# A change to a kernel

A Trainium2 kernel in raw Bass. Each change is traced through the code before it is run; then its result is given, and at the end why.

## The inputs

From the reference program:

~~~python
kernel_name = 'mk_seq_preln_d1_jaxref_r8_f879c2'
~~~

The reference program's inputs, by name, type and shape:

~~~text
L0_attn_x: float32 [8, 512, 128]
L0_attn_w_qkv: float32 [384, 128]
L0_attn_w_proj: float32 [128, 128]
L0_attn_q_norm_w: float32 [8]
L0_attn_k_norm_w: float32 [8]
L0_ffn_signatures_raw: float32 [64, 128]
L0_ffn_knot_values: float32 [8]
L0_ffn_temperature: float32 [1]
L0_ffn_compress_w1: float32 [128, 32]
L0_ffn_compress_b1: float32 [32]
L0_ffn_compress_w2: float32 [32, 2]
L0_ffn_compress_b2: float32 [2]
L0_ffn_spline_w1: float32 [64, 2, 16]
L0_ffn_spline_b1: float32 [64, 16]
L0_ffn_spline_w2: float32 [64, 16, 1]
L0_ffn_spline_b2: float32 [64, 1]
L0_ffn_directions: float32 [64, 128]
L0_ffn_norm_gamma: float32 [128]
L0_ffn_norm_beta: float32 [128]
L0_ffn_output_scale: float32 [1]
~~~

## The kernel

This version passes the check below. Parts that the changes do not touch are left out, as marked.

~~~python
from contextlib import ExitStack
import numpy as np
import concourse.bass as bass
from concourse import mybir
F32 = mybir.dt.float32
BF16 = mybir.dt.bfloat16
ALU = mybir.AluOpType
ACT = mybir.ActivationFunctionType
AX = mybir.AxisListType
P = 128
B, T, D = 8, 512, 128
H, HD = 16, 8
TT = T // P
NT = B * TT
NQ = H // 4
# ... lines 16 to 20 left out
SLOTS = 5
SW = 1024
VW = 32
# ... lines 24 to 29 stand in the diff
THETA = 32.0
# ... lines 31 to 34 left out
C_ID = 0
C_MASK = C_ID + P
C_COS = C_MASK + P
C_SIN = C_COS + TT * HD
C_STEP = C_SIN + TT * HD
C_J = C_STEP + KNOTS
C_PREF = C_J + KNOTS
# ... lines 42 to 44 left out
V_KW = V_QW + HD
V_KNOT = V_KW + HD
V_TEMP = V_KNOT + KNOTS
V_B1 = V_TEMP + 1
# ... lines 49 to 61 left out
def build(nc, x_d, wqkv_d, wproj_d, sig_d, cw1_d, tab_d, vec_d, const_d, out_d):
    with ExitStack() as ctx:
        def sb(name, shape, dt=F32):
            return ctx.enter_context(nc.sbuf_tensor(name, shape, dt))
        def psum(name, shape):
            return ctx.enter_context(nc.psum_tensor(name, shape, F32))
        def sem(name):
# ... lines 69 to 76 stand in the diff
        wproj = sb("wproj", [P, D])
        wsc = sb("wsc", [P, NSC])
        sig = sb("sig", [P, NTILE])
        sg = sb("sg", [P, 3, NTILE])
        csum = sb("csum", [P, 2, NCL])
# ... lines 82 to 88 stand in the diff
        xn = sb("xn", [P, TT, D])
        xnT = sb("xnT", [P, T])
        zqk = sb("zqk", [P, TT, 2 * D])
# ... lines 92 to 98 stand in the diff
        stq = sb("stq", [P, NQ, 2, T], BF16)
        stk = sb("stk", [P, NQ, 2, T], BF16)
        vaug = sb("vaug", [P, TT, H, VW])
        pt = sb("pt", [P, 2, SLOTS * SW])
# ... lines 103 to 114 stand in the diff
        wabs = sb("wabs", [P, 4])
# ... lines 116 to 118 left out
        nparts = sb("nparts", [P, TT * 4, NP])
# ... lines 120 to 126 stand in the diff
        mvc = sb("mvc", [P, NT, 2])
        lnrc = sb("lnrc", [P, 6, NT])
        psS = psum("psS", [P, 2, SW])
        psO = psum("psO", [P, 2, 512])
        psA = psum("psA", [P, 512])
        psC = psum("psC", [P, 512])
        scratch = nc.dram_tensor("stacks", [B, 2, H, 6, HD, T], BF16, kind="Internal").ap()
        (const_in, w_in, x0_in, x1_in, xr_in, out_done, scr_done,
         wsc_ready, rope_ready, zeros_ready,
# ... lines 136 to 146 stand in the diff
            "wsc_ready rope_ready zeros_ready "
# ... lines 148 to 181 stand in the diff
        ident = const[:, C_ID:C_ID + P]
        eps_ln = const[:, C_EPS:C_EPS + 1]
# ... lines 184 to 193 stand in the diff
            far = eng.value_load(beyond[0:1, 0:1], min_val=0, max_val=1)
            with eng.If(far > 0):
                main(True)
# ... lines 197 to 203 stand in the diff
        def _(sp):
            sp.dma_start(const[:, :], const_d).then_inc(const_in, 16)
            sp.dma_start(xs[:, 0], x_d[0].rearrange("(t p) d -> p t d", p=P)).then_inc(x0_in, 16)
            sp.dma_start(vec[:, :], vec_d.broadcast_to([P, NVEC])).then_inc(w_in, 16)
            sp.dma_start(wqkv[:, :], wqkv_d).then_inc(w_in, 16)
            sp.dma_start(xs[:, 1], x_d[1].rearrange("(t p) d -> p t d", p=P)).then_inc(x1_in, 16)
# ... lines 210 to 216 stand in the diff
                for qk, rows in enumerate((Q_PARTS, K_PARTS)):
                    sp.wait_ge(parts_done, i * 2 + (qk + 1))
                    for r in range(6):
                        sp.dma_start(scratch[i, qk, :, r], parts[:, qk, rows[r], :]).then_inc(scr_done, 16)
# ... lines 221 to 237 left out
            def body(b):
                k = place(b)
                if k < B - 1:
                    load_stacks(b + 1)
                if k < B - 2:
                    store_parts(b + 2)
# ... lines 244 to 251 left out
        def _(pe):
            def transposes(dst, srcs):
                for t, s in enumerate(srcs):
                    ins = nc.tensor.transpose(dst[:, t * P:(t + 1) * P], s, ident)
                return ins
# ... lines 257 to 263 left out
            def project(i, t):
                if t == 0:
                    pe.wait_ge(xnT_done, i + 1)
                else:
                    pe.wait_ge(z_copied, i * TT + t)
                nc.tensor.matmul(psA[:, 0:3 * D], xnT[:, t * P:(t + 1) * P], wqkv[:, :],
                                 start=True, stop=True).then_inc(z_done, 1)
            def qk_transposed(i, qk):
# ... lines 272 to 277 stand in the diff
                    pe.wait_ge(rest_done, 2 * i + 1)
                transposes(psA, [qkr[:, t, qk, :] for t in range(TT)]).then_inc(kt_done, 1)
            def maxima(b, j):
# ... lines 281 to 284 left out
                for e in range(4 * TT):
# ... lines 286 to 289 left out
                    bank = psS[:, j % 2, (e % 2) * 512:(e % 2) * 512 + 512]
# ... lines 291 to 337 left out
            def quad_transposed(b, j, free, value):
# ... lines 339 to 342 left out
                transposes(psC, [oT[:, j % 2, t * P:(t + 1) * P] for t in range(TT)]).then_inc(ot_done, 1)
            def heads_transposed(i):
                pe.wait_ge(on_done, (i + 1) * NQ)
                transposes(psC, [on[:, t, :] for t in range(TT)]).then_inc(op_done, 1)
# ... lines 347 to 353 stand in the diff
                pe.wait_ge(xf1_ready, i + 1)
                pe.wait_ge(free, value)
                transposes(psC, [xf1[:, t, :] for t in range(TT)]).then_inc(xt_done, 1)
# ... lines 357 to 365 stand in the diff
                    j = s // SLOTS
# ... lines 367 to 375 left out
                        scores(b + 1, jj, s % SLOTS)
# ... lines 377 to 406 stand in the diff
                            quad_transposed(b, 2, sc_copied, b)
# ... lines 408 to 414 stand in the diff
                    project(i, t)
# ... lines 416 to 421 left out
            def main(exact):
                if exact:
                    maxima(0, 0)
                for s in range(SLOTS):
# ... lines 426 to 448 stand in the diff
            def rsqrt_start(out, tmp, in_, scale, eps, log_sem, done_sem, i):
                nc.scalar.activation(tmp, in_, ACT.Ln, bias=eps, scale=scale).then_inc(log_sem, 1)
# ... lines 451 to 461 left out
            def copy_projected(i, t):
# ... lines 463 to 470 stand in the diff
                if s == 0 and later(b * NQ + j, 2):
# ... lines 472 to 477 stand in the diff
                for c in range(4):
# ... lines 479 to 481 left out
            def body(b, exact):
                k = place(b)
                for s in range(NQ * SLOTS):
                    j = s // SLOTS
                    jj = (j + 1) % NQ
                    if exact and s % SLOTS == 0:
                        if j < NQ - 1 and k < B:
                            load_shift(b, jj)
                        elif j == NQ - 1 and k < B - 1:
                            load_shift(b + 1, jj)
                    if j < NQ - 1 and k < B:
                        exponentials(b, jj, s % SLOTS)
# ... lines 494 to 514 stand in the diff
                copy_projected(0, t)
# ... lines 516 to 521 left out
            def main(exact):
                if exact:
                    load_shift(0, 0)
                for s in range(SLOTS):
# ... lines 526 to 548 stand in the diff
                rsqrt_start(lnrc[:, 1, c], lnrc[:, 0, c], mvc[:, c, 1], 1.0, eps_ln, ln3, r03, k)
        @block.vector
        def _(dve):
# ... lines 552 to 558 stand in the diff
                    ins.then_inc(prep_dve, 1)
                    dve.wait_ge(prep_dve, n[0])
# ... lines 561 to 590 left out
                half = HD // 2
                for qk in range(2):
# ... lines 593 to 596 left out
                    ins = ncv.tensor_tensor(swt[:, :, qk, half:HD], sin[:, :, half:HD],
# ... lines 598 to 674 left out
            def split(i, qk):
                dve.wait_ge(kt_done, 2 * i + (qk + 1))
                if qk == 0 and later(i, 1):
                    dve.wait_ge(scr_done, 12 * 16 * i)
                    dve.wait_ge(parts_done, 2 * i)
                ncv.tensor_copy(parts[:, qk, 0, :], psA[:, :]).then_inc(p1_done, 1)
                dve.wait_ge(p1_done, 2 * i + (qk + 1))
                ncv.tensor_tensor(rest[:, qk, :], psA[:, :], parts[:, qk, 0, :], ALU.subtract).then_inc(rest_done, 1)
                dve.wait_ge(rest_done, 2 * i + (qk + 1))
                ncv.tensor_copy(parts[:, qk, 1, :], rest[:, qk, :]).then_inc(p2_done, 1)
            def maxima(b, j):
                n = b * NQ + j
                for e in range(4 * TT):
# ... lines 688 to 691 left out
                    ncv.tensor_reduce(nmax[:, 0, qb * 4 + c:qb * 4 + c + 1],
                                      psS[:, j % 2, (e % 2) * 512:(e % 2) * 512 + (qb + 1) * P],
                                      axis=AX.X, op=ALU.max, negate=True).then_inc(smax_read, 1)
# ... lines 695 to 697 left out
                for r in range(NP):
                    if r < NP - 1:
# ... lines 700 to 702 left out
                        dst = nmax[:, 1, :] if r == 0 else nparts[:, :, 2]
                        ins = ncv.tensor_tensor(dst, nmax[:, r, :], nmax_b[:, r, :], ALU.subtract)
# ... lines 705 to 711 left out
            def copy_quad(b, j):
                n = b * NQ + j
                dve.wait_ge(pv_done, n + 1)
                if later(n, 2):
                    dve.wait_ge(ot_done, n - 1)
                ncv.tensor_copy(oT[:, j % 2, :], psO[:, j % 2, :]).then_inc(o_copied, 1)
            def normalise(b, j):
                n = b * NQ + j
                dve.wait_ge(ot_done, n + 1)
                o = psC[:, :].rearrange("p (t c w) -> p t c w", t=TT, w=VW)
                ncv.reciprocal(rec[:, :, :], o[:, :, :, HD]).then_inc(rec_done, 1)
                dve.wait_ge(rec_done, n + 1)
                if j == 0 and later(b, 1):
                    dve.wait_ge(op_done, b)
                ncv.tensor_tensor(on[:, :, 32 * j:32 * j + 32].rearrange("p t (c d) -> p t c d", d=HD),
                                  o[:, :, :, 0:HD], rec[:, :, :].unsqueeze(3).broadcast_to([P, TT, 4, HD]),
                                  ALU.mult).then_inc(on_done, 1)
# ... lines 729 to 732 left out
            def norm2_stats(i):
                dve.wait_ge(x1_done, i + 1)
                carry()
                stats(xs[:, i], st6b, mvb, stat2, mv2, i)
            def norm2(i):
# ... lines 738 to 743 left out
                for t in range(TT):
                    ins = ncv.tensor_scalar(xf1[:, t, :], xs[:, i, t, :], mvb[:, t, 0:1], lnrb[:, 4, t:t + 1],
                                            ALU.subtract, ALU.mult)
# ... lines 747 to 754 stand in the diff
                    j = s // SLOTS
                    jj = (j + 1) % NQ
                    if exact and s % SLOTS == 0:
                        if j < NQ - 1 and k < B:
# ... lines 759 to 789 stand in the diff
                    if s == 14:
# ... lines 791 to 794 left out
                    if s == 15 and k < B:
                        copy_quad(b, 2)
# ... lines 797 to 811 stand in the diff
            prepare()
# ... lines 813 to 837 left out
            def link(ins):
# ... lines 839 to 877 stand in the diff
            link(ncv.tensor_tensor(comp[:, :, :], comp[:, :, :],
# ... lines 879 to 906 stand in the diff
                    ins = ncv.bn_stats(st6c[:, t, :], xff[:, t, :])
# ... lines 908 to 931 left out
        def _(pool):
            ncg = nc.gpsimd
            one = const[:, C_J + 1:C_J + 2].unsqueeze(1)
# ... lines 935 to 941 left out
            def rotate_sin(i):
# ... lines 943 to 945 left out
                half = HD // 2
                for a, c in ((0, half), (half, 0)):
                    ins = ncg.tensor_tensor(b4[:, :, :, a:a + half], z4[:, :, :, c:c + half],
                                            sw[:, :, :, a:a + half].broadcast_to([P, 2 * TT, H, half]), ALU.mult)
                ins.then_inc(rope_b, 1)
            def split(i, qk):
                n = 2 * i + (qk + 1)
                pool.wait_ge(p2_done, n)
                ncg.tensor_tensor(parts[:, qk, 2, :], rest[:, qk, :], parts[:, qk, 1, :], ALU.subtract)\
                   .then_inc(parts_done, 1)
# ... lines 956 to 967 stand in the diff
            def body(b):
# ... lines 969 to 987 stand in the diff
                rotate_sin(i)
# ... lines 989 to 1021 stand in the diff
# ... lines 1022 to 1067 left out
~~~

## The check

Each version is built for the chip and then run in the instruction-level simulator with its race detector on. The run must end, and the outputs must be finite and agree with the reference within bounds. A version can fail by a data race, a semaphore race, a deadlock, NaN or inf, wrong values, a read of memory that it has not written, or a refusal by the build. The simulator fills memory that was never written with NaN and refuses most reads of bytes that still belong to an earlier tile.

## Change 1, to the kernel above

~~~diff
--- before.py
+++ after.py
@@ -24,6 +24,8 @@
 NTILE, TPC, NCL = 64, 8, 8
 GRID, COMP, KNOTS = 16, 32, 8
 NSC = NCL + NTILE + COMP
+NG = TT * NCL
+LINKS = 23
 TABW = 4 * GRID + 1 + D
 EPS_LN, EPS_RMS = 1e-5, 1e-6
 SCALE = HD ** -0.5
@@ -69,8 +71,8 @@
             return ctx.enter_context(nc.semaphore(name))
         xs = sb("xs", [P, B, TT, D])
         xf = sb("xf", [P, B, TT, D])
-        sc = sb("sc", [P, NT, NSC])
-        vtok = sb("vtok", [P, B, TT, D])
+        sc = sb("sc", [P, TT, NSC])
+        vtok = sb("vtok", [P, 2, TT, D])
         const = sb("const", [P, NCONST])
         vec = sb("vec", [P, NVEC])
         wqkv = sb("wqkv", [P, 3 * D])
@@ -82,7 +84,7 @@
         cwt = sb("cwt", [P, TT, 2, HD])
         swt = sb("swt", [P, TT, 2, HD])
         wsq = sb("wsq", [P, 2, HD])
-        tab = sb("tab", [NTILE, TABW])
+        tab = sb("tab", [P, TABW])
         st6 = sb("st6", [P, TT, 6])
         mv = sb("mv", [P, TT, 2])
         lnr = sb("lnr", [P, 6, TT])
@@ -92,7 +94,6 @@
         sq = sb("sq", [P, TT, 2 * D])
         rr = sb("rr", [P, 6, TT * 2 * H])
         zn = sb("zn", [P, TT, 2 * D])
-        rb = sb("rb", [P, TT, 2 * D])
         qkr = sb("qkr", [P, TT, 2, D])
         parts = sb("parts", [P, 2, NP, T], BF16)
         rest = sb("rest", [P, 2, T])
@@ -103,12 +104,21 @@
         oT = sb("oT", [P, 2, T])
         rec = sb("rec", [P, TT, 4])
         on = sb("on", [P, TT, D])
-        onT = sb("onT", [P, T])
+        turned = sb("turned", [P, T])
         st6b = sb("st6b", [P, TT, 6])
         mvb = sb("mvb", [P, TT, 2])
         lnrb = sb("lnrb", [P, 6, TT])
         xf1 = sb("xf1", [P, TT, D])
-        xfT = sb("xfT", [P, T])
+        got = sb("got", [P, B, TT, TABW])
+        hid = sb("hid", [P, B, TT, COMP])
+        ex, u7, gate, eq, pref, hot_c, sel, hot_t = (
+            sb(n, [P, NG]) for n in "ex u7 gate eq pref hot_c sel hot_t".split())
+        step = sb("step", [P, NG, KNOTS])
+        cell = sb("cell", [P, NG, KNOTS - 1])
+        line = sb("line", [P, NG, KNOTS - 1])
+        best = sb("best", [P, TT])
+        hot = sb("hot", [P, TT, NTILE])
+        hotT = sb("hotT", [P, 2 * P])
         gap = sb("gap", [P, 1])
         ident_b = sb("ident_b", [P, P], BF16)
         mask_b = sb("mask_b", [P, P], BF16)
@@ -120,7 +130,6 @@
         shift = sb("shift", [4 * NP, T], BF16)
         nrt = sb("nrt", [P, 2])
         dk = sb("dk", [P, KNOTS - 1])
-        top = sb("top", [P, NT])
         comp = sb("comp", [P, 2, NT])
         mag = sb("mag", [P, NT])
         st6c = sb("st6c", [P, NT, 6])
@@ -136,11 +145,11 @@
          stat1, mv1, ln1, r01, nw1, xn_ready, t1_done, xnT_done, z_done, z_copied, sq_done,
          ss_done, lnq, rq0, nwq, rq_done, zn_done, rope_a, rope_b, qkr_done,
          kt_done, p1_done, rest_done, p2_done, parts_done,
-         s_ready, exp_done, masks_ready, v_ready, pv_done, o_copied, ot_done, rec_done, on_done,
+         s_ready, exp_done, masks_ready, v_moved, v_ready, pv_done, o_copied, ot_done, rec_done, on_done,
          op_done, onT_done, pr_done, x1_done,
          stat2, mv2, ln2, r02, nw2, xf1_ready, xf_stored, xt_done, xfT_done, sc_done, sc_copied,
          beyond_ready, smax_ready, smax_read, nmax_step, nmax_ready, shift_ps, shift_ready, shift_in,
-         prep_dve, tail_dve, tail_pool, ex_done, u7_ready, line_ready, sel_ready, hot_ready, hot_done,
+         prep_dve, tail_dve, tail_pool, ex_done, gate_step, u7_ready, line_step, line_ready, sel_ready, hot_ready, hot_done,
          hotT_ready, got_done, got_copied, hid_ready, gelu_done, prod_ready, cpre_ready, tanh_done,
          stat3, mv3, ln3, r03, nw3, yn_ready, ygb_ready, out_ready) = [sem(n) for n in (
             "const_in w_in x0_in x1_in xr_in out_done scr_done "
@@ -148,34 +157,23 @@
             "stat1 mv1 ln1 r01 nw1 xn_ready t1_done xnT_done z_done z_copied sq_done "
             "ss_done lnq rq0 nwq rq_done zn_done rope_a rope_b qkr_done "
             "kt_done p1_done rest_done p2_done parts_done "
-            "s_ready exp_done masks_ready v_ready pv_done o_copied ot_done rec_done on_done "
+            "s_ready exp_done masks_ready v_moved v_ready pv_done o_copied ot_done rec_done on_done "
             "op_done onT_done pr_done x1_done "
             "stat2 mv2 ln2 r02 nw2 xf1_ready xf_stored xt_done xfT_done sc_done sc_copied "
             "beyond_ready smax_ready smax_read nmax_step nmax_ready shift_ps shift_ready shift_in "
-            "prep_dve tail_dve tail_pool ex_done u7_ready line_ready sel_ready hot_ready hot_done "
+            "prep_dve tail_dve tail_pool ex_done gate_step u7_ready line_step line_ready sel_ready hot_ready hot_done "
             "hotT_ready got_done got_copied hid_ready gelu_done prod_ready cpre_ready tanh_done "
             "stat3 mv3 ln3 r03 nw3 yn_ready ygb_ready out_ready").split()]
         stack_in = [sem(f"stack_in{j}") for j in range(NQ)]
-        NG = NT * NCL
-        ptf = pt[:, :, :].rearrange("p a n -> p (a n)")
-        got = ptf[:, 0:NT * TABW].rearrange("p (t n) -> p t n", n=TABW)
-        step = ptf[:, 0:NG * KNOTS].rearrange("p (g k) -> p g k", k=KNOTS)
-        cell = ptf[:, 2048:2048 + NG * (KNOTS - 1)].rearrange("p (g k) -> p g k", k=KNOTS - 1)
-        line = ptf[:, 4096:4096 + NG * (KNOTS - 1)].rearrange("p (g k) -> p g k", k=KNOTS - 1)
-        hot = ptf[:, 8192:8192 + NT * NTILE].rearrange("p (t n) -> p t n", n=NTILE)
-        hotT = vtok[:, :, :, :].rearrange("p b t d -> p (b t d)")[0:NTILE, :]
-        zf = zqk[:, :, :].rearrange("p t d -> p (t d)")
-        sf = sq[:, :, :].rearrange("p t d -> p (t d)")
-        ex, u7, gate, eq = (zf[:, n * NG:(n + 1) * NG] for n in range(4))
-        pref, hot_c, sel, hot_t = (sf[:, n * NG:(n + 1) * NG] for n in range(4))
-        hid = zn[:, :, :].rearrange("p t (a n) -> p (t a) n", n=COMP)
-        prod0 = rb[:, :, :].rearrange("p t (a n) -> p (t a) n", n=COMP)
+        hidf = hid[:, :, :, :].rearrange("p b t n -> p (b t) n")
+        gotf = got[:, :, :, :].rearrange("p b t n -> p (b t) n")
+        prod0 = zn[:, :, :].rearrange("p t (a n) -> p (t a) n", n=COMP)
         prod1 = qkr[:, :, :, :].rearrange("p t k (a n) -> p (t k a) n", n=COMP)
         m01 = rest[:, :, :].rearrange("p a (t n) -> p a t n", n=GRID)
         xsf = xs[:, :, :, :].rearrange("p b t d -> p (b t) d")
         xff = xf[:, :, :, :].rearrange("p b t d -> p (b t) d")
         z4 = zn[:, :, :].rearrange("p t (k h d) -> p (t k) h d", k=2, h=H)
-        b4 = rb[:, :, :].rearrange("p t (k h d) -> p (t k) h d", k=2, h=H)
+        b4 = sq[:, :, :].rearrange("p t (k h d) -> p (t k) h d", k=2, h=H)
         q4 = qkr[:, :, :, :].rearrange("p t k (h d) -> p (t k) h d", h=H)
         cw = cwt[:, :, :, :].rearrange("p t k d -> p (t k) d").unsqueeze(2)
         sw = swt[:, :, :, :].rearrange("p t k d -> p (t k) d").unsqueeze(2)
@@ -184,10 +182,11 @@
         eps_rms = const[:, C_EPS + 1:C_EPS + 2]
         block = ctx.enter_context(nc.Block())
         def over_batches(eng, body):
-            body(0)
-            with eng.Fori(1, B - 3) as b:
+            for b in range(2):
                 body(b)
-            for b in range(B - 3, B + 1):
+            with eng.Fori(2, B - 3) as b:
+                body(b)
+            for b in range(B - 3, B + 2):
                 body(b)
         def either(eng, main):
             eng.wait_ge(beyond_ready, 1)
@@ -197,7 +196,7 @@
             with eng.Else():
                 main(False)
         def place(b):
-            return b if isinstance(b, int) else 1
+            return b if isinstance(b, int) else 2
         def later(i, n):
             return i >= n if isinstance(i, int) else True
         @block.sync
@@ -210,7 +209,8 @@
             sp.dma_start(sig[:, :], sig_d).then_inc(w_in, 16)
             sp.dma_start(wproj[:, :], wproj_d).then_inc(w_in, 16)
             sp.dma_start(wsc[:, NCL + NTILE:NSC], cw1_d).then_inc(w_in, 16)
-            sp.dma_start(tab[:, :], tab_d).then_inc(w_in, 16)
+            sp.dma_start(tab[0:NTILE, :], tab_d).then_inc(w_in, 16)
+            sp.dma_start(tab[NTILE:P, :], tab_d).then_inc(w_in, 16)
             for i in range(2, B):
                 sp.dma_start(xs[:, i], x_d[i].rearrange("(t p) d -> p t d", p=P)).then_inc(xr_in, 16)
             def store_parts(i):
@@ -272,6 +272,8 @@
                 if qk == 0:
                     pe.wait_ge(qkr_done, i + 1)
                     pe.wait_ge(z_copied, (i + 1 if later(i, 1) else 2) * TT)
+                    if later(i, 4):
+                        pe.wait_ge(got_copied, 2 * i - 6)
                     if isinstance(i, int) and i == 1:
                         pe.wait_ge(rest_done, 2)
                 else:
@@ -347,7 +349,7 @@
             def output_projection(i):
                 pe.wait_ge(onT_done, i + 1)
                 for t in range(TT):
-                    ins = nc.tensor.matmul(psC[:, t * D:(t + 1) * D], onT[:, t * P:(t + 1) * P], wproj[:, :],
+                    ins = nc.tensor.matmul(psC[:, t * D:(t + 1) * D], turned[:, t * P:(t + 1) * P], wproj[:, :],
                                            start=True, stop=True)
                 ins.then_inc(pr_done, 1)
             def router_transposed(i, free, value):
@@ -357,9 +359,29 @@
             def router_scores(i):
                 pe.wait_ge(xfT_done, i + 1)
                 for t in range(TT):
-                    ins = nc.tensor.matmul(psC[:, t * NSC:(t + 1) * NSC], xfT[:, t * P:(t + 1) * P], wsc[:, :],
+                    ins = nc.tensor.matmul(psC[:, t * NSC:(t + 1) * NSC], turned[:, t * P:(t + 1) * P], wsc[:, :],
                                            start=True, stop=True)
                 ins.then_inc(sc_done, 1)
+            def hot_transposed(i):
+                pe.wait_ge(hot_ready, i + 1)
+                if isinstance(i, int) and i >= B - 4:
+                    pe.wait_ge(rest_done, 2 * B)
+                else:
+                    pe.wait_ge(z_copied, (i + 5) * TT)
+                if later(i, 1):
+                    pe.wait_ge(got_copied, 2 * i)
+                transposes(psA, [hot[:, 2 * u:2 * u + 2, :].rearrange("p t n -> p (t n)") for u in range(2)])\
+                    .then_inc(hot_done, 1)
+            def gather(i, a):
+                if a == 0:
+                    pe.wait_ge(hotT_ready, i + 1)
+                else:
+                    pe.wait_ge(got_copied, 2 * i + 1)
+                half = slice(NTILE * a, NTILE * (a + 1))
+                for u in range(2):
+                    ins = nc.tensor.matmul(psA[:, u * 256:u * 256 + TABW], hotT[half, u * P:(u + 1) * P], tab[half, :],
+                                           start=True, stop=True)
+                ins.then_inc(got_done, 1)
             def body(b, exact):
                 k = place(b)
                 for s in range(NQ * SLOTS):
@@ -377,30 +399,35 @@
                     if s % SLOTS > 0 and k < B:
                         attend(b, j, (0, 2, 1, 3)[s % SLOTS - 1])
                     if k < B - 2:
-                        if s == 0:
+                        if s == 1:
                             norm_transposed(b + 2)
-                        if s in (2, 4, 6, 8):
-                            project(b + 2, s // 2 - 1)
-                        if s == 16:
+                        if s in (3, 5, 7, 9):
+                            project(b + 2, (s - 3) // 2)
+                        if s == 17:
                             qk_transposed(b + 2, 0)
-                        if s == 18:
+                        if s == 19:
                             qk_transposed(b + 2, 1)
-                    if s == 2 and k >= 1:
+                    if k >= 2:
+                        if s == 11:
+                            hot_transposed(b - 2)
+                        if s in (13, 15):
+                            gather(b - 2, (s - 13) // 2)
+                    if s == 2 and 1 <= k <= B:
                         quad_transposed(b - 1, 3, on_done, b * NQ - 1)
-                    if s == 5 and k >= 1:
+                    if s == 5 and 1 <= k <= B:
                         heads_transposed(b - 1)
-                    if s == 7 and k >= 1:
+                    if s == 7 and 1 <= k <= B:
                         output_projection(b - 1)
                     if s == 9 and k < B:
                         quad_transposed(b, 0, x1_done if k >= 1 else None, b)
                     if s == 12 and k < B:
                         quad_transposed(b, 1, on_done, b * NQ + 1)
-                    if s == 14 and k >= 1:
+                    if s == 14 and 1 <= k <= B:
                         if k < B:
                             router_transposed(b - 1, on_done, b * NQ + 2)
                         else:
                             router_transposed(b - 1, x1_done, b)
-                    if s == 16 and k >= 1:
+                    if s == 16 and 1 <= k <= B:
                         router_scores(b - 1)
                     if s == 18 and k < B:
                         if k >= 1:
@@ -408,7 +435,7 @@
                         else:
                             quad_transposed(b, 2, on_done, b * NQ + 2)
             pe.wait_ge(const_in, 16)
-            pe.wait_ge(w_in, 6 * 16)
+            pe.wait_ge(w_in, 7 * 16)
             for i in range(2):
                 norm_transposed(i)
                 for t in range(TT):
@@ -426,23 +453,6 @@
                     scores(0, 0, s)
                 over_batches(pe, lambda b: body(b, exact))
             either(pe, main)
-            pe.wait_ge(hot_ready, 1)
-            for q in range(NT // 4):
-                if q >= 2:
-                    pe.wait_ge(hotT_ready, q - 1)
-                bank = (psA, psC)[q % 2]
-                for t in range(4):
-                    ins = nc.tensor.transpose(bank[0:NTILE, t * P:(t + 1) * P], hot[:, 4 * q + t, :], ident)
-                ins.then_inc(hot_done, 1)
-            for q in range(NT // 2):
-                pe.wait_ge(hotT_ready, q // 2 + 1)
-                if q >= 4:
-                    pe.wait_ge(got_copied, q - 3)
-                for t in range(2):
-                    ins = nc.tensor.matmul(psS[:, (q % 4) // 2, (q % 2) * 512 + t * 256:(q % 2) * 512 + t * 256 + TABW],
-                                           hotT[:, (2 * q + t) * P:(2 * q + t + 1) * P], tab[:, :],
-                                           start=True, stop=True)
-                ins.then_inc(got_done, 1)
         @block.scalar
         def _(act):
             nc.scalar.preload_act_table_set("natural_log_exp_and_others")
@@ -463,8 +473,9 @@
                 act.wait_ge(z_done, i * TT + (t + 1))
                 if t == 0 and later(i, 1):
                     act.wait_ge(zn_done, i)
+                    act.wait_ge(v_moved, i)
                 nc.scalar.activation(zqk[:, t, :], psA[:, 0:2 * D], ACT.Copy)
-                nc.scalar.activation(vtok[:, i, t, :], psA[:, 2 * D:3 * D], ACT.Copy).then_inc(z_copied, 1)
+                nc.scalar.activation(vtok[:, 0, t, :], psA[:, 2 * D:3 * D], ACT.Copy).then_inc(z_copied, 1)
             def exponentials(b, j, s):
                 g = b * (NQ * SLOTS) + (j * SLOTS + s)
                 act.wait_ge(s_ready, g + 1)
@@ -472,6 +483,23 @@
                     act.wait_ge(pv_done, b * NQ + (j - 1))
                 nc.scalar.activation(pt[:, j % 2, s * SW:(s + 1) * SW], psS[:, (j * SLOTS + s) % 2, :],
                                      ACT.Exp).then_inc(exp_done, 1)
+            def gate_exp(i, r):
+                if r == 0:
+                    act.wait_ge(sc_copied, i + 1)
+                    if later(i, 1):
+                        act.wait_ge(u7_ready, 2 * i)
+                    nc.scalar.activation(ex[:, :].rearrange("p (t c) -> p t c", c=NCL), sc[:, :, 0:NCL], ACT.Exp,
+                                         scale=nrt[:, 0:1]).then_inc(ex_done, 1)
+                else:
+                    act.wait_ge(sel_ready, i + 1)
+                    nc.scalar.activation(ex[:, :], sel[:, :], ACT.Exp, scale=nrt[:, 0:1]).then_inc(ex_done, 1)
+            def copy_hot(i):
+                act.wait_ge(hot_done, i + 1)
+                nc.scalar.activation(hotT[:, :], psA[:, 0:2 * P], ACT.Copy).then_inc(hotT_ready, 1)
+            def copy_got(i, a):
+                act.wait_ge(got_done, 2 * i + (a + 1))
+                src = psA[:, :].rearrange("p (t n) -> p t n", t=2)
+                nc.scalar.activation(got[:, i, a:TT:2, :], src[:, :, 0:TABW], ACT.Copy).then_inc(got_copied, 1)
             def load_shift(b, j):
                 n = b * NQ + j
                 act.wait_ge(shift_ready, n + 1)
@@ -494,21 +522,30 @@
                     elif j == NQ - 1 and k < B - 1:
                         exponentials(b + 1, jj, s % SLOTS)
                     if k < B - 2:
-                        if s in (2, 4, 6, 8):
-                            copy_projected(b + 2, s // 2 - 1)
-                        if s == 10:
+                        if s in (3, 5, 7, 9):
+                            copy_projected(b + 2, (s - 3) // 2)
+                        if s == 11:
                             norm_heads(b + 2)
+                    if k >= 2:
+                        if s == 4:
+                            gate_exp(b - 2, 1)
+                        if s == 12:
+                            copy_hot(b - 2)
+                        if s in (13, 15):
+                            copy_got(b - 2, (s - 13) // 2)
                     if k < B - 3 and s == 15:
                         norm1(b + 3)
-                    if k >= 1:
+                    if 1 <= k <= B:
                         if s == 6:
                             act.wait_ge(op_done, b)
-                            nc.scalar.activation(onT[:, :], psC[:, :], ACT.Copy).then_inc(onT_done, 1)
+                            nc.scalar.activation(turned[:, :], psC[:, :], ACT.Copy).then_inc(onT_done, 1)
                         if s == 11:
                             norm2(b - 1)
                         if s == 15:
                             act.wait_ge(xt_done, b)
-                            nc.scalar.activation(xfT[:, :], psC[:, :], ACT.Copy).then_inc(xfT_done, 1)
+                            nc.scalar.activation(turned[:, :], psC[:, :], ACT.Copy).then_inc(xfT_done, 1)
+                        if s == 18:
+                            gate_exp(b - 1, 0)
             act.wait_ge(const_in, 16)
             norm1(0)
             for t in range(TT):
@@ -526,23 +563,10 @@
                     exponentials(0, 0, s)
                 over_batches(act, lambda b: body(b, exact))
             either(act, main)
-            act.wait_ge(sc_copied, B)
-            nc.scalar.activation(ex.rearrange("p (t c) -> p t c", c=NCL), sc[:, :, 0:NCL], ACT.Exp,
-                                 scale=nrt[:, 0:1]).then_inc(ex_done, 1)
-            act.wait_ge(sel_ready, 1)
-            nc.scalar.activation(ex, sel, ACT.Exp, scale=nrt[:, 0:1]).then_inc(ex_done, 1)
-            act.wait_ge(hid_ready, 1)
-            nc.scalar.activation(hid, hid, ACT.Gelu).then_inc(gelu_done, 1)
-            for q in range(NT // 4):
-                act.wait_ge(hot_done, q + 1)
-                nc.scalar.activation(hotT[:, q * 4 * P:(q + 1) * 4 * P], (psA, psC)[q % 2][0:NTILE, :], ACT.Copy)\
-                  .then_inc(hotT_ready, 1)
+            act.wait_ge(hid_ready, B)
+            nc.scalar.activation(hidf, hidf, ACT.Gelu).then_inc(gelu_done, 1)
             act.wait_ge(cpre_ready, 1)
             nc.scalar.activation(comp[:, :, :], comp[:, :, :], ACT.Tanh).then_inc(tanh_done, 1)
-            for q in range(NT // 2):
-                act.wait_ge(got_done, q + 1)
-                src = psS[:, (q % 4) // 2, (q % 2) * 512:(q % 2) * 512 + 512].rearrange("p (t n) -> p t n", t=2)
-                nc.scalar.activation(got[:, 2 * q:2 * q + 2, :], src[:, :, 0:TABW], ACT.Copy).then_inc(got_copied, 1)
             for k in range(NT // G):
                 act.wait_ge(mv3, k + 1)
                 c = slice(k * G, (k + 1) * G)
@@ -552,7 +576,7 @@
             ncv = nc.vector
             def prepare():
                 dve.wait_ge(const_in, 16)
-                dve.wait_ge(w_in, 6 * 16)
+                dve.wait_ge(w_in, 7 * 16)
                 n = [0]
                 def link(ins):
                     n[0] += 1
@@ -747,8 +771,56 @@
                 ins.then_inc(xf1_ready, 1)
             def copy_scores(i):
                 dve.wait_ge(sc_done, i + 1)
-                ncv.tensor_copy(sc4[:, i], psC[:, 0:TT * NSC]).then_inc(sc_copied, 1)
-            sc4 = sc[:, :, :].rearrange("p (b t) n -> p b (t n)", b=B)
+                if later(i, 1):
+                    dve.wait_ge(hid_ready, i)
+                    dve.wait_ge(ex_done, 2 * i)
+                ncv.tensor_copy(sc[:, :, :].rearrange("p t n -> p (t n)"), psC[:, 0:TT * NSC]).then_inc(sc_copied, 1)
+            def link(ins, i, n):
+                ins.then_inc(gate_step, 1)
+                dve.wait_ge(gate_step, i * LINKS + n)
+            def gates_start(i, r):
+                n = r * 12
+                dve.wait_ge(ex_done, 2 * i + (r + 1))
+                link(ncv.tensor_scalar(ex[:, :], ex[:, :], 1.0, None, ALU.add), i, n + 1)
+                link(ncv.reciprocal(gate[:, :], ex[:, :]), i, n + 2)
+                ncv.tensor_scalar(u7[:, :], gate[:, :], float(KNOTS - 1), None, ALU.mult).then_inc(u7_ready, 1)
+            def gates_finish(i, r, dst):
+                n = r * 12
+                shape = [P, NG, KNOTS]
+                dve.wait_ge(u7_ready, 2 * i + (r + 1))
+                link(ncv.tensor_tensor(step[:, :, :], u7[:, :].unsqueeze(2).broadcast_to(shape),
+                                       const[:, C_STEP:C_STEP + KNOTS].unsqueeze(1).broadcast_to(shape),
+                                       ALU.is_ge), i, n + 3)
+                link(ncv.tensor_tensor(cell[:, :, :], step[:, :, 0:KNOTS - 1], step[:, :, 1:KNOTS], ALU.subtract),
+                     i, n + 4)
+                dve.wait_ge(line_ready, 2 * i + (r + 1))
+                link(ncv.tensor_tensor(cell[:, :, :], cell[:, :, :], line[:, :, :], ALU.mult), i, n + 5)
+                link(ncv.tensor_reduce(gate[:, :], cell[:, :, :], axis=AX.X, op=ALU.add), i, n + 6)
+                g3, e3, p3, d3 = (a[:, :].rearrange("p (t c) -> p t c", c=NCL) for a in (gate, eq, pref, dst))
+                each = best[:, :].unsqueeze(2).broadcast_to([P, TT, NCL])
+                link(ncv.tensor_reduce(best[:, :], g3, axis=AX.X, op=ALU.max), i, n + 7)
+                link(ncv.tensor_tensor(e3, g3, each, ALU.is_ge), i, n + 8)
+                link(ncv.tensor_tensor(p3, e3, const[:, C_PREF:C_PREF + 8].unsqueeze(1).broadcast_to([P, TT, NCL]),
+                                       ALU.mult), i, n + 9)
+                link(ncv.tensor_reduce(best[:, :], p3, axis=AX.X, op=ALU.max), i, n + 10)
+                link(ncv.tensor_tensor(d3, p3, each, ALU.is_equal), i, n + 11)
+            def choose_cluster(i):
+                gates_finish(i, 0, hot_c)
+                c3 = hot_c[:, :].rearrange("p (t c) -> p t c", c=NCL)
+                s4 = step[:, :, :].rearrange("p (t a) c -> p t a c", t=TT)
+                link(ncv.tensor_tensor(s4, sc[:, :, NCL:NCL + NTILE].rearrange("p t (c a) -> p t a c", c=NCL),
+                                       c3.unsqueeze(2).broadcast_to([P, TT, TPC, NCL]), ALU.mult), i, 12)
+                ncv.tensor_reduce(sel[:, :].rearrange("p (t a) -> p t a", a=TPC), s4, axis=AX.X, op=ALU.add)\
+                   .then_inc(sel_ready, 1)
+            def choose_tile(i):
+                gates_finish(i, 1, hot_t)
+                c3 = hot_c[:, :].rearrange("p (t c) -> p t c", c=NCL)
+                t3 = hot_t[:, :].rearrange("p (t c) -> p t c", c=NCL)
+                if later(i, 1):
+                    dve.wait_ge(hot_done, i)
+                ncv.tensor_tensor(hot[:, :, :].rearrange("p t (c a) -> p t c a", c=NCL),
+                                  c3.unsqueeze(3).broadcast_to([P, TT, NCL, TPC]),
+                                  t3.unsqueeze(2).broadcast_to([P, TT, NCL, TPC]), ALU.mult).then_inc(hot_ready, 1)
             def body(b, exact):
                 k = place(b)
                 for s in range(NQ * SLOTS):
@@ -759,31 +831,38 @@
                             maxima(b, jj)
                         elif j == NQ - 1 and k < B - 1:
                             maxima(b + 1, jj)
-                    if s == 0 and k >= 1:
+                    if s == 0 and 1 <= k <= B:
                         copy_quad(b - 1, 3)
-                    if s == 1 and k < B - 2:
+                    if s == 1 and k >= 2:
+                        choose_cluster(b - 2)
+                    if s == 2 and k < B - 2:
                         copy_norm(b + 2)
-                    if s == 3 and k >= 1:
+                    if s == 3 and 1 <= k <= B:
                         normalise(b - 1, 3)
                     if s == 5:
                         if k < B:
                             copy_quad(b, 0)
                         if k < B - 2:
                             head_sums(b + 2, 0)
-                    if s == 8 and k >= 1:
+                    if s == 6 and k >= 2:
+                        gates_start(b - 2, 1)
+                    if s == 8 and 1 <= k <= B:
                         residual(b - 1)
                     if s == 9:
+                        if 1 <= k <= B:
+                            norm2_stats(b - 1)
+                        if k >= 2:
+                            choose_tile(b - 2)
+                    if s == 10:
+                        if k < B:
+                            normalise(b, 0)
+                            copy_quad(b, 1)
                         if k < B - 2:
                             head_sums(b + 2, 1)
-                        if k >= 1:
-                            norm2_stats(b - 1)
-                    if s == 10 and k < B:
-                        normalise(b, 0)
-                        copy_quad(b, 1)
-                    if s == 11 and k < B - 2:
+                    if s == 12 and k < B - 2:
                         head_norm(b + 2)
                         rotate_cos(b + 2)
-                    if s == 12 and k >= 1:
+                    if s == 12 and 1 <= k <= B:
                         norm2(b - 1)
                     if s == 13 and k < B:
                         normalise(b, 1)
@@ -797,15 +876,17 @@
                     if s == 16 and k < B - 3:
                         norm1(b + 3)
                     if s == 17:
-                        if k >= 1:
+                        if 1 <= k <= B:
                             copy_scores(b - 1)
-                        if k < B - 2:
-                            split(b + 2, 0)
+                    if s == 18 and k < B - 2:
+                        split(b + 2, 0)
                     if s == 19:
+                        if 1 <= k <= B:
+                            gates_start(b - 1, 0)
+                        if k < B:
+                            normalise(b, 2)
                         if k < B - 2:
                             split(b + 2, 1)
-                        if k < B:
-                            normalise(b, 2)
             norm1_stats(0)
             norm1(0)
             copy_norm(0)
@@ -839,39 +920,6 @@
                 n[0] += 1
                 ins.then_inc(tail_dve, 1)
                 dve.wait_ge(tail_dve, n[0])
-            def first_of_largest(src, dst):
-                g3, e3, p3, d3 = (a.rearrange("p (t c) -> p t c", c=NCL) for a in (src, eq, pref, dst))
-                link(ncv.tensor_reduce(top[:, :], g3, axis=AX.X, op=ALU.max))
-                link(ncv.tensor_tensor(e3, g3, top[:, :].unsqueeze(2).broadcast_to([P, NT, NCL]), ALU.is_ge))
-                link(ncv.tensor_tensor(p3, e3, const[:, C_PREF:C_PREF + 8].unsqueeze(1).broadcast_to([P, NT, NCL]),
-                                       ALU.mult))
-                link(ncv.tensor_reduce(top[:, :], p3, axis=AX.X, op=ALU.max))
-                link(ncv.tensor_tensor(d3, p3, top[:, :].unsqueeze(2).broadcast_to([P, NT, NCL]), ALU.is_equal))
-            def calibrate(r):
-                dve.wait_ge(ex_done, r + 1)
-                link(ncv.tensor_scalar(ex, ex, 1.0, None, ALU.add))
-                link(ncv.reciprocal(gate, ex))
-                ncv.tensor_scalar(u7, gate, float(KNOTS - 1), None, ALU.mult).then_inc(u7_ready, 1)
-                dve.wait_ge(u7_ready, r + 1)
-                link(ncv.tensor_tensor(step, u7.unsqueeze(2).broadcast_to([P, NG, KNOTS]),
-                                       const[:, C_STEP:C_STEP + KNOTS].unsqueeze(1).broadcast_to([P, NG, KNOTS]),
-                                       ALU.is_ge))
-                link(ncv.tensor_tensor(cell, step[:, :, 0:KNOTS - 1], step[:, :, 1:KNOTS], ALU.subtract))
-                dve.wait_ge(line_ready, r + 1)
-                link(ncv.tensor_tensor(line, line,
-                                       vec[:, V_KNOT:V_KNOT + KNOTS - 1].unsqueeze(1).broadcast_to([P, NG, KNOTS - 1]),
-                                       ALU.add))
-                link(ncv.tensor_tensor(cell, cell, line, ALU.mult))
-                link(ncv.tensor_reduce(gate, cell, axis=AX.X, op=ALU.add))
-            calibrate(0)
-            first_of_largest(gate, hot_c)
-            s4 = step[:, :, :].rearrange("p (t a) c -> p t a c", t=NT)
-            c3 = hot_c.rearrange("p (t c) -> p t c", c=NCL)
-            t3 = hot_t.rearrange("p (t c) -> p t c", c=NCL)
-            link(ncv.tensor_tensor(s4, sc[:, :, NCL:NCL + NTILE].rearrange("p t (c a) -> p t a c", c=NCL),
-                                   c3.unsqueeze(2).broadcast_to([P, NT, TPC, NCL]), ALU.mult))
-            ncv.tensor_reduce(sel.rearrange("p (t a) -> p t a", a=TPC), s4, axis=AX.X, op=ALU.add)\
-               .then_inc(sel_ready, 1)
             dve.wait_ge(prod_ready, 2)
             ncv.tensor_reduce(comp[:, 0, :], prod0, axis=AX.X, op=ALU.add)
             link(ncv.tensor_reduce(comp[:, 1, :], prod1, axis=AX.X, op=ALU.add))
@@ -879,28 +927,23 @@
                                    vec[:, V_B2:V_B2 + 2].unsqueeze(2).broadcast_to([P, 2, NT]), ALU.add))
             cpre = ncv.tensor_copy(mag[:, :], comp[:, 0, :])
             cpre.then_inc(cpre_ready, 1)
-            calibrate(1)
-            first_of_largest(gate, hot_t)
-            ncv.tensor_tensor(hot[:, :, :].rearrange("p t (c a) -> p t c a", c=NCL),
-                              c3.unsqueeze(3).broadcast_to([P, NT, NCL, TPC]),
-                              t3.unsqueeze(2).broadcast_to([P, NT, NCL, TPC]), ALU.mult).then_inc(hot_ready, 1)
             dve.wait_ge(tanh_done, 1)
-            dve.wait_ge(got_copied, NT // 2)
-            w1 = got[:, :, 0:2 * GRID].rearrange("p t (a n) -> p a t n", a=2)
+            dve.wait_ge(got_copied, 2 * B)
+            w1 = gotf[:, :, 0:2 * GRID].rearrange("p t (a n) -> p a t n", a=2)
             for a in range(2):
                 ins = ncv.tensor_tensor(m01[:, a], w1[:, a], comp[:, a, :].unsqueeze(2).broadcast_to([P, NT, GRID]),
                                         ALU.mult)
             link(ins)
             link(ncv.tensor_tensor(m01[:, 0], m01[:, 0], m01[:, 1], ALU.add))
-            link(ncv.tensor_tensor(m01[:, 0], m01[:, 0], got[:, :, 2 * GRID:3 * GRID], ALU.add))
+            link(ncv.tensor_tensor(m01[:, 0], m01[:, 0], gotf[:, :, 2 * GRID:3 * GRID], ALU.add))
             link(ncv.tensor_scalar(m01[:, 0], m01[:, 0], 0.0, None, ALU.max))
-            link(ncv.tensor_tensor(m01[:, 1], m01[:, 0], got[:, :, 3 * GRID:4 * GRID], ALU.mult))
+            link(ncv.tensor_tensor(m01[:, 1], m01[:, 0], gotf[:, :, 3 * GRID:4 * GRID], ALU.mult))
             link(ncv.tensor_reduce(mag[:, :], m01[:, 1], axis=AX.X, op=ALU.add))
-            link(ncv.tensor_tensor(mag[:, :], mag[:, :], got[:, :, 4 * GRID], ALU.add))
+            link(ncv.tensor_tensor(mag[:, :], mag[:, :], gotf[:, :, 4 * GRID], ALU.add))
             link(ncv.tensor_scalar(mag[:, :], mag[:, :], vec[:, V_OS:V_OS + 1], None, ALU.mult))
             def spline_out(k):
                 c = slice(k * G, (k + 1) * G)
-                direction = got[:, c, 4 * GRID + 1:TABW]
+                direction = gotf[:, c, 4 * GRID + 1:TABW]
                 link(ncv.tensor_tensor(direction, direction, mag[:, c].unsqueeze(2).broadcast_to([P, G, D]), ALU.mult))
                 link(ncv.tensor_tensor(xff[:, c, :], xff[:, c, :], direction, ALU.add))
                 for t in range(k * G, (k + 1) * G):
@@ -956,12 +999,35 @@
             def values(b, j):
                 if later(b, 1):
                     pool.wait_ge(pv_done, b * NQ + (j - (NQ - 1)))
-                else:
-                    pool.wait_ge(z_copied, TT)
-                v = vtok[:, b, :, 32 * j:32 * j + 32].rearrange("p t (c d) -> p t c d", d=HD)
+                pool.wait_ge(v_moved, b + 1)
+                v = vtok[:, 1, :, 32 * j:32 * j + 32].rearrange("p t (c d) -> p t c d", d=HD)
                 ncg.tensor_tensor(vaug[:, :, 4 * j:4 * j + 4, 0:HD], v,
                                   one.unsqueeze(1).broadcast_to([P, TT, 4, HD]), ALU.mult)\
                    .then_inc(v_ready, 1)
+            def move_values(i):
+                pool.wait_ge(z_copied, (i + 1) * TT)
+                if later(i, 1):
+                    pool.wait_ge(v_ready, i * NQ)
+                ncg.tensor_tensor(vtok[:, 1], vtok[:, 0], one.broadcast_to([P, TT, D]), ALU.mult).then_inc(v_moved, 1)
+            def lines(i, r):
+                n = 2 * (2 * i + r)
+                shape = [P, NG, KNOTS - 1]
+                pool.wait_ge(u7_ready, 2 * i + (r + 1))
+                ncg.tensor_tensor(line[:, :, :], u7[:, :].unsqueeze(2).broadcast_to(shape),
+                                  const[:, C_J:C_J + KNOTS - 1].unsqueeze(1).broadcast_to(shape), ALU.subtract)\
+                   .then_inc(line_step, 1)
+                pool.wait_ge(line_step, n + 1)
+                ncg.tensor_tensor(line[:, :, :], line[:, :, :], dk[:, :].unsqueeze(1).broadcast_to(shape), ALU.mult)\
+                   .then_inc(line_step, 1)
+                pool.wait_ge(line_step, n + 2)
+                ncg.tensor_tensor(line[:, :, :], line[:, :, :],
+                                  vec[:, V_KNOT:V_KNOT + KNOTS - 1].unsqueeze(1).broadcast_to(shape), ALU.add)\
+                   .then_inc(line_ready, 1)
+            def hidden(i):
+                pool.wait_ge(sc_copied, i + 1)
+                ncg.tensor_tensor(hid[:, i], sc[:, :, NCL + NTILE:NSC],
+                                  vec[:, V_B1:V_B1 + COMP].unsqueeze(1).broadcast_to([P, TT, COMP]), ALU.add)\
+                   .then_inc(hid_ready, 1)
             def store_xf(i):
                 pool.wait_ge(xf1_ready, i + 1)
                 ncg.tensor_tensor(xf[:, i], xf1[:, :, :], one.broadcast_to([P, TT, D]), ALU.mult).then_inc(xf_stored, 1)
@@ -969,19 +1035,28 @@
                 k = place(b)
                 if 1 <= k < B:
                     values(b, 3)
+                if k >= 2:
+                    lines(b - 2, 0)
                 if k < B - 1:
+                    move_values(b + 1)
                     values(b + 1, 0)
+                if k >= 2:
+                    lines(b - 2, 1)
+                if k < B - 1:
                     values(b + 1, 1)
                 if k < B - 2:
                     rotate_sin(b + 2)
-                if k >= 1:
+                if 1 <= k <= B:
                     store_xf(b - 1)
                 if k < B - 1:
                     values(b + 1, 2)
+                if 1 <= k <= B:
+                    hidden(b - 1)
                 if k < B - 2:
                     split(b + 2, 0)
                     split(b + 2, 1)
             pool.wait_ge(rope_ready, 1)
+            move_values(0)
             for j in range(NQ):
                 values(0, j)
             for i in range(2):
@@ -989,33 +1064,18 @@
                 split(i, 0)
                 split(i, 1)
             over_batches(pool, body)
-            pool.wait_ge(sc_copied, B)
-            ncg.tensor_tensor(hid, sc[:, :, NCL + NTILE:NSC],
-                              vec[:, V_B1:V_B1 + COMP].unsqueeze(1).broadcast_to([P, NT, COMP]), ALU.add)\
-               .then_inc(hid_ready, 1)
-            def lines(r):
-                pool.wait_ge(u7_ready, r + 1)
-                shape = [P, NG, KNOTS - 1]
-                ncg.tensor_tensor(line, u7.unsqueeze(2).broadcast_to(shape),
-                                  const[:, C_J:C_J + KNOTS - 1].unsqueeze(1).broadcast_to(shape), ALU.subtract)\
-                   .then_inc(tail_pool, 1)
-                pool.wait_ge(tail_pool, r + 1)
-                ncg.tensor_tensor(line, line, dk[:, :].unsqueeze(1).broadcast_to(shape), ALU.mult)\
-                   .then_inc(line_ready, 1)
-            lines(0)
             pool.wait_ge(gelu_done, 1)
             for a, prod in enumerate((prod0, prod1)):
                 w2 = vec[:, V_W2 + a * COMP:V_W2 + (a + 1) * COMP]
-                ncg.tensor_tensor(prod, hid, w2.unsqueeze(1).broadcast_to([P, NT, COMP]), ALU.mult)\
+                ncg.tensor_tensor(prod, hidf, w2.unsqueeze(1).broadcast_to([P, NT, COMP]), ALU.mult)\
                    .then_inc(prod_ready, 1)
-            lines(1)
             for k in range(NT // G):
                 c = slice(k * G, (k + 1) * G)
                 pool.wait_ge(yn_ready, k + 1)
                 ncg.tensor_tensor(xff[:, c, :], xff[:, c, :],
                                   vec[:, V_GAM:V_GAM + D].unsqueeze(1).broadcast_to([P, G, D]), ALU.mult)\
                    .then_inc(tail_pool, 1)
-                pool.wait_ge(tail_pool, 3 + k)
+                pool.wait_ge(tail_pool, k + 1)
                 ncg.tensor_tensor(xff[:, c, :], xff[:, c, :],
                                   vec[:, V_BET:V_BET + D].unsqueeze(1).broadcast_to([P, G, D]), ALU.add)\
                    .then_inc(ygb_ready, 1)
~~~

### Trace

1. The diff in order.
- Sizes: NG = 4·8 = 32, LINKS = 23. `sc` shrinks to one batch; `vtok` to two slots; `tab` to 128 partitions. `rb`, `onT`, `xfT`, `top` go; `turned`, `got`, `hid`, the gate buffers, `hot`, `hotT` come.
- Semaphores `v_moved`, `gate_step`, `line_step` are added. The aliases in `pt`, `zqk`, `sq`, `vtok` go; `b4` becomes a view of `sq`, `prod0` of `zn`.
- `over_batches` runs 0, 1, a loop 2..4, then 5..9; `place` returns 2.
- SP: `tab` is loaded twice. PE: `hot_transposed` and `gather` in psA, steps shifted by one. ACT: `gate_exp`, `copy_hot`, `copy_got`. DVE: gates per batch. Pool: `move_values`, `lines`, `hidden` per batch. The tails shrink.

2. Space. Added: got 24704, hid 4096, eight small buffers 1024, step 1024, cell and line 1792, hot 1024, hotT 1024, best 16, so 34704 bytes. Removed: 11648 + 12288 + 4096 + 2048 + 128 = 30208. The growth is 4496. The printed large buffers come to roughly 190 KiB by a coarse count, against about 208 KiB usable; some declarations are left out, so no exact total exists.

3. `w_in`: vec, wqkv, sig, wproj, cw1 and two tab loads make seven. PE and DVE wait `7 * 16`. Pool's batch work starts behind `rope_ready`, and the new vec reads sit behind DVE increments made after `prepare`. Both halves of `tab` are written before `gather`.

4. `vtok`. Can ACT overwrite slot 0 before Pool moved it? `copy_projected(i, 0)` waits `v_moved >= i`. Can Pool overwrite slot 1 under `values`? `move_values(i)` waits `v_ready >= i*NQ`. Body b=0: move_values(1) needs z_copied 8 (prologue) and v_ready 4 (values(0, 0..3)). Body b=2: move_values(3) needs z_copied 16 and v_ready 12; values(2,3) precedes it on Pool and needs pv_done 8, finished with batch 1.
Prologue: copy_projected(1,0) waits v_moved 1, hence Pool, hence `rope_ready`; `prepare()` follows copy_norm(0) directly on DVE, needing only loads in what is printed. No cycle appears.

5. psA, the shared bank. In body b PE writes: norm transposes s1, project(b+2) at s3, 5, 7, 9, hot at s11, gather at s13, 15, qk at s17, 19.
- hot_transposed(i), i=b-2, waits `z_copied (i+5)*TT`: b=2 gives 20, meaning batches 0..4 copied, and project(4) has just run. b=5 gives 32. b=6 has i=4, so the other arm waits `rest_done 16`, the last DVE read of psA.
- gather a=0 waits `hotT_ready`, behind ACT's read; a=1 waits `got_copied 2i+1`.
- qk_transposed(i) waits `2*i - 6`: i=4 gives 2, both copies of batch 0; i=7 gives 8, both copies of batch 3.
- The next norm transposes lie in left-out lines; their predecessor is the same qk read by `split` as before. Every printed ACT/DVE read is ordered before the next PE write.

6. Row tiles. The PSUM page of the Trainium skill warns of two row tiles writing one bank at once. The a=0 matmuls use rows 0–63 and a=1 rows 64–127, but `got_copied` separates them. Outputs are 193 columns at 0 and 256, ending at 449, inside one bank.

7. Indices. The transpose of `hot[:, 2u:2u+2, :]` puts tile 2u on partitions 0..63 and 2u+1 on 64..127. Half a therefore yields token tile 2u+a at column u*256, and `a:TT:2` stores it there. Right. `hotT` is rewritten only after hot_done i+1, whose PE instruction waits got_copied 2i, so gather(i-1) has ended.

8. `gate_step`. r=0 uses 1,2 then 3..11, then 12; r=1 uses 13,14 and 15..23. Execution is start(i,0) at body i+1 s19, cluster at body i+2 s1, start r=1 at s6, tile at s9, then start(i+1,0) at s19. The counts ascend without interleaving: i=0 ends at 23, i=1 starts at 24. `link` is later redefined with one argument in the tail, after the batches by its printed position; `either` itself is in left-out lines.

9. Gate buffers. ex: gate_exp(i,0) waits u7_ready 2i, after the linked reciprocal. sel: choose_cluster(i+1) runs after gates_start(i+1,0), whose ex_done is 2i+3, beyond the exp that reads sel. u7 and line: each DVE rewrite follows a wait on line_ready; each Pool rewrite of line follows a u7_ready issued after the linked cell product. sc: copy_scores(i) waits hid_ready i and ex_done 2i, and DVE's own read was linked. hot: choose_tile waits hot_done i.

10. `b4` in `sq`. Pool's rotate_sin reads zn, which follows the reductions of sq through the norm chain. The next squares on sq come at s5 of the next body, after the rotated sum that precedes the split in s18. The lines that write sq, and the prologue's interleaving of the first two batches, are left out; nothing printed contradicts the order.

11. `turned`. ACT's s15 write waits xt_done; router_transposed waited xf1_ready, which follows x1_done and so the projection. ACT's s6 write waits op_done; heads_transposed follows quad transposes that waited sc_copied, hence the router matmuls.

12. Deadlock. Body b: DVE s1 needs lines(b-2,0), behind values(b,3) with pv_done 4b: met. ACT s4 needs sel from DVE s1. DVE s6 needs ACT s4. DVE s9 needs lines(b-2,1), behind values(b+1,0) with pv_done 4b+1, PE s4. PE s11 needs DVE s9; ACT s12 needs PE s11; ACT s13 and 15 need the gathers; PE s17 needs ACT s15; DVE s18 needs PE s17; PE s19 needs DVE s18. DVE head_sums at s5 and s10 need copies at ACT s5 and s9. DVE s17 needs hidden(b-2) from the previous Pool body. DVE s19 needs ACT s18, which needs DVE s17. All edges point forward.

13. End. b=9 runs only k>=2 work for batch 7, and the printed old k>=1 branches are capped. The tail waits hid_ready 8 and got_copied 16, both matching the increments. `tail_pool` has one increment per k, waited as k+1. prod0 in zn (1024 elements) is written after all rotations.

14. Forecast. No fault was found. The riskiest new access is ACT's and PE's use of psA amid projections, closed by `pe.wait_ge(z_copied, (i + 5) * TT)` and `2 * i - 6`. The remaining doubt is sq holding b4 in the left-out prologue and the exact space total. A pass is expected.

Verdict before the run: it passes the check (chance of passing: 82 in 100).

### Result

The version passed the check.

## Why change 1 passed

A near version failed with a data race:

~~~text
RaceCondition: Single-core race (core 0)
READ(vtok) without proper synchronization with prior op WRITE(vtok) which is Pool instruction #23, but this READ is only synchronized with Pool instructions through #20.
Prior Instruction I-11283 :  PL TensorTensor wait:S[v_ready]>=4 out=[dt.float32@vtok_set+512:[[1024, 128], [1, 512]]] in=[dt.float32@vtok_set:[[1024, 128], [1, 512]], dt.float32@const_set+329:[[346, 128], [0, 4], [0, 128]]] op=AluOpType.mult  update:S[v_moved]++1
[cut]
~~~

From that version to this one:

~~~diff
--- before.py
+++ after.py
@@ -1000,6 +1000,5 @@
                 if later(b, 1):
                     pool.wait_ge(pv_done, b * NQ + (j - (NQ - 1)))
-                else:
-                    pool.wait_ge(v_moved, 1)
+                pool.wait_ge(v_moved, b + 1)
                 v = vtok[:, 1, :, 32 * j:32 * j + 32].rearrange("p t (c d) -> p t c d", d=HD)
                 ncg.tensor_tensor(vaug[:, :, 4 * j:4 * j + 4, 0:HD], v,
~~~

The change makes Pool both the writer and the reader of slot 1. `move_values(i)` writes `vtok[:, 1]`, and `values(b, j)` reads it later on Pool. The only printed reader of slot 1 is `values`, on Pool, so the message implies the rule: issue order on Pool alone does not count as synchronisation.

`pool.wait_ge(v_moved, b + 1)` supplies it. Only `move_values` increments `v_moved`. In body b, `move_values(b + 1)` raises it to b+2, and `values(b + 1, 0)` waits for exactly b+2. `values(b, 3)` runs before that move and needs only b+1. The reverse hazard closes at `pool.wait_ge(v_ready, i * NQ)`.

The near version waited `v_moved` only for batch 0; later batches had just `pv_done`, which shows attention progress on PE; for `values(b, 0)` nothing printed ties that progress to Pool's newest copy. The message's writer waits `v_ready>=4`, so it is `move_values(1)`, writing at offset 512, slot 1. The reader is not printed; likely it is `values(1, 0)`.

Before the change ACT wrote `vtok[:, i]`, one slot per batch. There `pv_done` probably sufficed, because PE waits `z_copied` in `qk_transposed` before the attention that `pv_done` counts. That wait shows ACT's copy, which comes before the copy that Pool now makes.

On a chip. No chip run of this version is shown, and a pass in the simulator leaves that open.

The trace in hindsight. The deciding pair is missing, though: step 4 tests overwriting slots 0 and 1, but never the read of slot 1 after its copy, and step 14 names psA as the riskiest access. `pool.wait_ge(v_moved, b + 1)` is never quoted. Step 8 errs in one clause: `either` is not left out, since its lines are printed, partly in the kernel and partly as context of the diff. Otherwise steps 5 and 8 to 12 recount correctly on the printed lines.

Step 10, parts of steps 5, 8 and 12, and the 190 KiB in step 2 rest on left-out lines or a coarse count. The pass settles, for the simulator, step 14's doubts about space and `sq`.

To carry over. When a change moves a buffer's copy onto the engine that later reads it, check that every reading trip, not only the first, has a wait or an explicit drain that covers that copy's completion; a wait on another engine's progress need not cover it.
